# A change to a kernel

A Trainium2 kernel in raw Bass. Each change is traced through the code before it is run; then its result is given, and at the end why.

## The inputs

From the reference program:

~~~python
kernel_name = 'mk_vit_tower_cls_d2_tok_img256_r4_d49b25'
~~~

The reference program's inputs, by name, type and shape:

~~~text
x: float32 [32, 3, 64, 64]
cls_tok: float32 [1, 1, 64]
L0_tok_W: float32 [64, 768]
L0_tok_b: float32 [64]
L0_attn_W_qk: float32 [2, 64, 64]
L0_attn_b_qk: float32 [2, 64]
L0_attn_W_v: float32 [64, 64]
L0_attn_b_v: float32 [64]
L0_attn_gamma: float32 [64]
L0_attn_beta: float32 [64]
L0_ffn_W_fx: float32 [64, 512]
L0_ffn_b_fx: float32 [512]
L0_ffn_W_x: float32 [64, 512]
L0_ffn_b_x: float32 [512]
L0_ffn_W_slice: float32 [64, 64]
L0_ffn_b_slice: float32 [64]
L0_ffn_W_q: float32 [64, 64]
L0_ffn_W_k: float32 [64, 64]
L0_ffn_W_v: float32 [64, 64]
L0_ffn_W_out: float32 [512, 64]
L0_ffn_b_out: float32 [64]
L0_ffn_temperature: float32 [1, 8, 1, 1]
L1_attn_Wq: float32 [64, 64]
L1_attn_Wk: float32 [64, 64]
L1_attn_Wv: float32 [64, 64]
L1_attn_Wo: float32 [64, 64]
L1_ffn_gate_w: float32 [64, 16]
L1_ffn_gate_b: float32 [16]
L1_ffn_w1: float32 [16, 64, 128]
L1_ffn_w2: float32 [16, 64, 128]
L1_ffn_w3: float32 [16, 128, 64]
~~~

## The kernel

This version passes the check below. Parts that the changes do not touch are left out, as marked.

~~~python
from contextlib import ExitStack
import concourse.bass as bass
from concourse import mybir
F32 = mybir.dt.float32
F32R = mybir.dt.float32r
ALU = mybir.AluOpType
ACT = mybir.ActivationFunctionType
AX_X = mybir.AxisListType.X
EPS = 1e-5
def vit_tower_kernel(nc, x, cls_tok, tok_W, tok_b, a0_W_qk, a0_b_qk, a0_W_v, a0_b_v, a0_gamma, a0_beta,
                     f0_W_fx, f0_b_fx, f0_W_x, f0_b_x, f0_W_slice, f0_b_slice, f0_W_q, f0_W_k, f0_W_v,
                     f0_W_out, f0_b_out, f0_temperature, a1_Wq, a1_Wk, a1_Wv, a1_Wo,
                     f1_gate_w, f1_gate_b, f1_w1, f1_w2, f1_w3, out):
    B, C, IMG, _ = x.shape
    D = cls_tok.shape[2]
    PATCH = 16
    HP = IMG // PATCH
    N = HP * HP + 1
    G = 6
    R = G * N
    NT = -(-B // G)
    TP = NT * R
    T = B * N
    H = f0_temperature.shape[1]
    HH = H // 2
    S = f0_W_slice.shape[1]
    E, _, HID = f1_w1.shape
    A = D + 1
    HALF = T // 2
    XC = HALF // N
    FIRST = (512 // R) * R
# ... lines 32 to 37 stand in the diff
    with ExitStack() as ctx:
        def sb(name, shape, dt=F32):
            return ctx.enter_context(nc.sbuf_tensor(name, shape, dt))
        def sem(name):
            return ctx.enter_context(nc.semaphore(name))
        bank = [ctx.enter_context(nc.psum_tensor(f"bank{i}", [128, 512], F32)) for i in range(8)]
        region = sb("region", [128, 2 * G * H * S])
# ... lines 45 to 51 left out
        zx = region[0:R, :].rearrange("p (a i n) -> p a i n", a=2, i=G)
# ... lines 53 to 66 left out
        wout = sb("wout", [128, HH, D])
        bout = sb("bout", [D, 1])
        temp = sb("temp", [A, H])
        l1q = sb("l1q", [D, D])
        l1k = sb("l1k", [D, D])
# ... lines 72 to 79 stand in the diff
        imgmask = sb("imgmask", [R, G])
        same = sb("same", [R, R])
# ... lines 82 to 88 stand in the diff
        wvT = sb("wvT", [128, D])
        rtemp = sb("rtemp", [A, H])
        ws = sb("ws", [A, H * S])
        qT = sb("qT", [128, HH, A])
        kT = sb("kT", [128, HH, A])
        gram = sb("gram", [A, H, A])
        wvo = sb("wvo", [128, HH, D])
# ... lines 96 to 99 left out
        hT0 = sb("hT0", [D, TP])
        h = sb("h", [R, NT, D])
        musum = sb("musum", [R, NT])
# ... lines 103 to 109 stand in the diff
        kmax = sb("kmax", [D, B])
        ksum = sb("ksum", [D, B])
        krec = sb("krec", [D, B])
        kexp = sb("kexp", [D, T])
        smT = sb("smT", [D, TP])
        q0T = sb("q0T", [D, TP])
        qsT = sb("qsT", [D, TP])
# ... lines 117 to 120 left out
        mv = sb("mv", [D, 2])
        bnl = sb("bnl", [D, 1])
        bnr = sb("bnr", [D, 1])
        bna = sb("bna", [D, 1])
        bnm = sb("bnm", [D, 1])
# ... lines 126 to 132 stand in the diff
        sexp = sb("sexp", [R, 2, H, S])
        sw = sb("sw", [R, 4, H, S])
        neps = sb("neps", [R, 2, H, S])
        nrec = sb("nrec", [R, 2, H, S])
        sn = sb("sn", [R, 4, H, S])
        mm = sb("mm", [R, 2, H, R])
        lg = sb("lg", [128, 2, H, S])
        fe = sb("fe", [128, 2, G // 2, H, S])
        umax = sb("umax", [128, NT, G // 2, H])
# ... lines 142 to 148 stand in the diff
        gmax = sb("gmax", [R, NT])
        gd = sb("gd", [R, NT, E])
        ge = sb("ge", [R, NT, E])
        gc = sb("gc", [R, NT, E])
        gr = sb("gr", [R, NT])
        gs1 = sb("gs1", [R, NT, E])
# ... lines 155 to 174 stand in the diff
            xv = x.rearrange("b c (hp i) w -> c b hp (i w)", hp=HP)
            sp.dma_start(tokw[:, :], tok_W).then_inc(s["tokw_in"], 16)
# ... lines 177 to 184 stand in the diff
            full = NT - 1
            sp.dma_start(ov[0:full * R, :].rearrange("(t p) d -> p t d", p=R), xn[:, 0:full, :]).then_inc(s["stored"], 16)
            sp.dma_start(ov[full * R:T, :], xn[0:rows[full], full, :]).then_inc(s["stored"], 16)
            sp.wait_ge(s["stored"], 32)
# ... lines 189 to 201 left out
        def _(act):
# ... lines 203 to 210 left out
            def evac(dst, src):
                return nc.scalar.activation(dst, src, ACT.Copy)
# ... lines 213 to 221 left out
            nc.scalar.activation(qT[:, :, :], bank[4][:, 0:HH * A].rearrange("p (k d) -> p k d", k=HH), ACT.Copy,
                                 scale=float(D) ** -0.5).then_inc(s["ab_sb"], 1)
# ... lines 224 to 228 left out
            for i in range(2):
                evac(gram[:, i::2, :],
                     bank[i][0:A, 0:HH * A].rearrange("p (k d) -> p k d", k=HH)).then_inc(s["gram_sb"], 1)
            act.wait_ge(s["vo_ps"], 1)
            for i in range(2):
                evac(vo[:, :].rearrange("p (h d) -> p h d", h=H)[:, i::2, :],
                     bank[6 + i][0:A, 0:HH * D].rearrange("p (k d) -> p k d", k=HH)).then_inc(s["vo_sb"], 1)
            act.wait_ge(s["l1_ps"], 1)
            evac(g1[:, :], bank[4][0:D, 0:D]).then_inc(s["l1_sb"], 1)
            evac(l1oT[:, :], bank[4][0:D, D:2 * D]).then_inc(s["l1_sb"], 1)
            act.wait_ge(s["l1b_ps"], 1)
            evac(vo1[:, :], bank[5][0:D, 0:D]).then_inc(s["l1b_sb"], 1)
            for k in range(0, NCH, 2):
# ... lines 242 to 245 left out
                evac(pixT[:, 0, :], bank[0][:, :]).then_inc(s["pix_even"], 1)
            act.wait_ge(s["tok_ps"], NCH)
            for j in range(HP):
                nc.scalar.activation(
# ... lines 250 to 262 stand in the diff
            for i in range(2):
                act.wait_ge(s["q_ps"], i + 1)
                evac(q0T[:, i * HALF:(i + 1) * HALF], bank[2 + i][0:D, 0:HALF]).then_inc(s["q_sb"], 1)
            act.wait_ge(s["v_ps"], 1)
            evac(v0[:, :, :], bank[4][0:R, 0:NT * D].rearrange("p (t d) -> p t d", t=NT)).then_inc(s["v_sb"], 1)
            act.wait_ge(s["k_sub"], 2)
# ... lines 269 to 278 stand in the diff
                    n = 2 * hd + i
                    act.wait_ge(s["t1_ps"], n + 1)
                    evac(t1[:, hd, i * HALF:(i + 1) * HALF], bank[n % 4][0:A, 0:HALF]).then_inc(s["t1_even"], 1)
            def slice_exp(t):
# ... lines 283 to 285 left out
                nc.scalar.activation(sexp[0:rows[t], t % 2], sexp[0:rows[t], t % 2], ACT.Exp).then_inc(s["s_exp"], 1)
            def norm_eps(t):
                act.wait_ge(s["n_ps"], t + 1)
                if t >= 2:
                    act.wait_ge(s["n_rec"], t - 1)
                nc.scalar.activation(neps[0:rows[t], t % 2],
                                     bank[4][0:rows[t], :].rearrange("p (h g) -> p h g", h=H), ACT.Identity,
                                     bias=EPSC[0:rows[t], 0:1]).then_inc(s["n_eps"], 1)
            def spread_z(t):
                act.wait_ge(s["z_ps"], t + 1)
# ... lines 296 to 314 stand in the diff
                        act.wait_ge(s["r_ps"], t - 1)
                    nc.scalar.activation(fe[:, t % 2, p], lg[:, u % 2], ACT.Exp).then_inc(s["u_exp"], 1)
            def r_out(t):
                act.wait_ge(s["r_ps"], t + 1)
                if t >= 2:
                    act.wait_ge(s["p_ps"], t - 1)
                evac(rT[:, t % 2, :, 0:rows[t]],
                     bank[3][:, 0:HH * R].rearrange("p (k r) -> p k r", k=HH)[:, :, 0:rows[t]]).then_inc(s["r_sb"], 1)
            def o_out(t):
                act.wait_ge(s["o_ps"], t + 1)
# ... lines 325 to 341 stand in the diff
                act.wait_ge(s["t_ps"], i + 1)
                evac(qsT[:, i * HALF:(i + 1) * HALF], bank[i][0:D, 0:HALF]).then_inc(s["t_sb"], 1)
# ... lines 344 to 354 stand in the diff
                    act.wait_ge(s["e_hid"], n - 1)
                nc.scalar.activation(silu[:, n % 2, :], bank[n % 2][:, 0:HALF], ACT.Silu).then_inc(s["e_silu"], 1)
            act.wait_ge(s["e_out"], 2 * E)
            for i in range(2):
                evac(hT0[:, i * HALF:(i + 1) * HALF], bank[6 + i][0:D, 0:HALF]).then_inc(s["e_outT"], 1)
        @block.gpsimd
        def _(pool):
# ... lines 362 to 372 left out
            def link(ins):
                made[0] += 1
                ins.then_inc(s["const"], 1)
                pool.wait_ge(s["const"], made[0])
# ... lines 377 to 379 left out
            link(nc.gpsimd.memset(ident[:, :], 0.0))
            select(ident[:, :], [[-1, 128]], 0, 1, ALU.not_equal, 1.0)
            link(nc.gpsimd.memset(xT[D:A, :], 1.0))
            link(nc.gpsimd.memset(hT0[:, T:TP], 0.0))
            link(nc.gpsimd.memset(e64[:, 0:D], 0.0))
            link(nc.gpsimd.memset(e64[:, D:A], 1.0))
            link(nc.gpsimd.memset(smT[:, T:TP], 0.0))
# ... lines 387 to 392 stand in the diff
            same3 = same[:, :].rearrange("p (i n) -> p i n", i=G)
            link(nc.gpsimd.memset(same[:, :], 1.0))
            select(same3, [[-N, G], [0, N]], 0, 1, ALU.is_ge, 0.0)
            select(same3, [[N, G], [0, N]], N - 1, -1, ALU.is_ge, 0.0)
            causal3 = causal[:, :].rearrange("p (i n) -> p i n", i=G)
            for l in range(N):
# ... lines 399 to 404 left out
            for t in range(0, NT, 2):
                pool.wait_ge(s["v_sb"], 1)
                if t >= 2:
                    pool.wait_ge(s["lam_ps"], t - 1)
                nc.gpsimd.tensor_tensor(vexp[:, 0], v0[:, t:t + 1, :].to_broadcast([R, G, D]),
                                        imgmask[:, :].unsqueeze(2).to_broadcast([R, G, D]), ALU.mult).then_inc(s["vexp_p"], 1)
            def weights(t):
# ... lines 412 to 415 left out
                rt = rows[t]
                nc.gpsimd.tensor_tensor(sw[0:rt, t % 4], sexp[0:rt, t % 2],
                                        srec[0:rt, t, :].unsqueeze(2).to_broadcast([rt, H, S]), ALU.mult).then_inc(s["s_w"], 1)
            def normed(t):
                pool.wait_ge(s["n_rec"], t + 1)
                pool.wait_ge(s["s_w"], t + 1)
                if t >= 4:
                    pool.wait_ge(s["l_ps"], sum(pairs[0:t - 3]))
                    pool.wait_ge(s["snT_ps"], t - 3)
# ... lines 425 to 434 stand in the diff
                return nc.vector.tensor_copy(dst, src)
            dve.wait_ge(s["f0_in"], 16 * 16)
            nc.vector.tensor_scalar(rtemp[:, :], temp[:, :], 0.1, 5.0, ALU.max, ALU.min).then_inc(s["rt"], 1)
            dve.wait_ge(s["rt"], 1)
            nc.vector.reciprocal(rtemp[:, :], rtemp[:, :]).then_inc(s["rt"], 1)
            dve.wait_ge(s["rt"], 2)
            dve.wait_ge(s["ws_ps"], 1)
            for i in range(2):
                nc.vector.tensor_tensor(ws[:, :].rearrange("p (h g) -> p h g", h=H)[:, i::2, :],
# ... lines 444 to 450 stand in the diff
                if k >= 2:
                    dve.wait_ge(s["tok_ps"], k - 1)
                cp(pixT[:, 1, :], bank[1][:, :]).then_inc(s["pix_odd"], 1)
            dve.wait_ge(s["small_in"], 5 * 16)
            cp(hT0[:, 0:T].rearrange("p (b n) -> p b n", n=N)[:, :, 0:1],
               cls[:, 0:1].unsqueeze(1).to_broadcast([D, B, 1])).then_inc(s["tok_sb"], 1)
            dve.wait_ge(s["htm_ps"], 1)
            cp(h[:, :, :], bank[3][0:R, 0:NT * D].rearrange("p (t d) -> p t d", t=NT)).then_inc(s["h_upd"], 1)
            def layernorm(k):
                dve.wait_ge(s["h_upd"], k + 1)
                nc.vector.tensor_reduce(musum[:, :], h[:, :, :], AX_X, ALU.add).then_inc(s["ln_sum"], 1)
                dve.wait_ge(s["ln_sum"], k + 1)
                nc.vector.scalar_tensor_tensor(out=xc[:, :, :], in0=musum[:, :].unsqueeze(2).to_broadcast([R, NT, D]),
# ... lines 464 to 469 stand in the diff
                dve.wait_ge(s["ln_ps"], k + 1)
                cp(xT[0:D, FIRST:TP], bank[7][0:D, 0:TP - FIRST]).then_inc(s["ln_xT"], 1)
            layernorm(0)
            for i in range(2):
                dve.wait_ge(s["k_ps"], i + 1)
                nc.vector.tensor_reduce(kmax[:, i * XC:(i + 1) * XC], bank[i][0:D, 0:HALF].rearrange("p (b n) -> p b n", n=N),
                                        AX_X, ALU.max).then_inc(s["k_max"], 1)
                dve.wait_ge(s["k_max"], i + 1)
                nc.vector.tensor_tensor(kexp[:, i * HALF:(i + 1) * HALF].rearrange("p (b n) -> p b n", n=N),
                                        bank[i][0:D, 0:HALF].rearrange("p (b n) -> p b n", n=N),
                                        kmax[:, i * XC:(i + 1) * XC].unsqueeze(2).to_broadcast([D, XC, N]),
                                        ALU.subtract).then_inc(s["k_sub"], 1)
            dve.wait_ge(s["k_exp"], 1)
            kv = kexp[:, :].rearrange("p (b n) -> p b n", n=N)
            nc.vector.tensor_reduce(ksum[:, :], kv, AX_X, ALU.add).then_inc(s["k_sum"], 1)
            dve.wait_ge(s["k_sum"], 1)
            nc.vector.reciprocal(krec[:, :], ksum[:, :]).then_inc(s["k_rec"], 1)
            dve.wait_ge(s["k_rec"], 1)
            nc.vector.tensor_tensor(smT[:, 0:T].rearrange("p (b n) -> p b n", n=N), kv,
                                    krec[:, :].unsqueeze(2).to_broadcast([D, B, N]), ALU.mult).then_inc(s["k_sm"], 1)
            for t in range(NT + 1):
                if t < NT and t % 2:
                    dve.wait_ge(s["v_sb"], 1)
                    if t >= 2:
                        dve.wait_ge(s["lam_ps"], t - 1)
                    nc.vector.tensor_tensor(vexp[:, 1], v0[:, t:t + 1, :].to_broadcast([R, G, D]),
                                            imgmask[:, :].unsqueeze(2).to_broadcast([R, G, D]), ALU.mult).then_inc(s["vexp_d"], 1)
                if t >= 1:
                    dve.wait_ge(s["lam_ps"], t)
# ... lines 499 to 504 stand in the diff
            nc.vector.tensor_tensor(bnm[:, :], mv[:, 0:1], bna[:, :], ALU.mult).then_inc(s["bn_m"], 1)
            dve.wait_ge(s["bn_m"], 1)
            nc.vector.tensor_tensor(bnc[:, :], beta[:, :], bnm[:, :], ALU.subtract).then_inc(s["bn_c"], 1)
            dve.wait_ge(s["q_sb"], 2)
# ... lines 509 to 520 left out
            def residual(k, ps):
                nc.vector.tensor_tensor(h[:, :, :], h[:, :, :], ps[0:R, 0:NT * D].rearrange("p (t d) -> p t d", t=NT),
                                        ALU.add).then_inc(s["h_upd"], 1)
# ... lines 524 to 532 left out
            def slice_softmax(t):
                rt = rows[t]
                ps = bank[0][0:rt, :].rearrange("p (h g) -> p h g", h=H)
# ... lines 536 to 542 left out
            def slice_sum(t):
                rt = rows[t]
                dve.wait_ge(s["s_exp"], t + 1)
                nc.vector.tensor_reduce(ssum[0:rt, t, :], sexp[0:rt, t % 2], AX_X, ALU.add).then_inc(s["s_sum"], 1)
                dve.wait_ge(s["s_sum"], t + 1)
                nc.vector.reciprocal(srec[0:rt, t, :], ssum[0:rt, t, :]).then_inc(s["s_rec"], 1)
            def norm_rec(t):
# ... lines 550 to 552 left out
                nc.vector.reciprocal(nrec[0:rows[t], t % 2], neps[0:rows[t], t % 2]).then_inc(s["n_rec"], 1)
            def mask_pairs(ps_sem, dst, sb_sem, t, used):
                rt = rows[t]
                dve.wait_ge(ps_sem, t + 1)
                if t >= 2:
                    dve.wait_ge(used, t - 1)
                for i in range(2):
                    nc.vector.tensor_tensor(
# ... lines 561 to 570 stand in the diff
                    if u >= 2:
# ... lines 572 to 579 stand in the diff
                    dve.wait_ge(s["u_sum"], u + 1)
                    nc.vector.reciprocal(urec[:, t % 2, :, p], usum[:, t % 2, p, :]).then_inc(s["u_rec"], 1)
            def scale_weights(t):
                np_ = pairs[t]
                dve.wait_ge(s["et_ps"], t + 1)
                dve.wait_ge(s["u_rec"], sum(pairs[0:t + 1]))
                if t >= 2:
                    dve.wait_ge(s["r_ps"], t - 1)
                for i in range(2):
                    for j in range(2):
                        src, dst = (slice(a * S, (a + 1) * S) for a in (i, j))
                        def view(a):
                            return a.rearrange("p k (q i n) -> p k q i n", q=G // 2, i=2)[:, :, 0:np_, j, :]
                        nc.vector.tensor_tensor(
                            view(etx[dst, t % 2, i::2, :]),
                            view(bank[1][src, 0:HH * R].rearrange("p (k r) -> p k r", k=HH)),
                            urec[dst, t % 2, i::2, 0:np_].unsqueeze(3).to_broadcast([S, HH, np_, N]),
                            ALU.mult).then_inc(s["et_sb"], 1)
            for i in range(NT + 3):
                if i < NT:
# ... lines 600 to 614 stand in the diff
            mask_attention(1, None)
# ... lines 616 to 621 stand in the diff
                ins.then_inc(s["g_step"], 1)
                dve.wait_ge(s["g_step"], steps[0])
            gps = bank[3][0:R, 0:NT * E].rearrange("p (t e) -> p t e", t=NT)
            def over(a):
                return a[:, :].unsqueeze(2).to_broadcast([R, NT, E])
            ranks = rev[:, :].unsqueeze(1).to_broadcast([R, NT, E])
            dve.wait_ge(s["g_ps"], 1)
            step(nc.vector.tensor_reduce(gmax[:, :], gps, AX_X, ALU.max))
            nc.vector.tensor_tensor(gd[:, :, :], gps, over(gmax), ALU.subtract).then_inc(s["g_sub"], 1)
            dve.wait_ge(s["g_sub"], 1)
# ... lines 632 to 640 left out
            step(nc.vector.tensor_tensor(gs2[:, :, :], gs1[:, :, :], gs2[:, :, :], ALU.add))
            dve.wait_ge(s["g_exp"], 1)
            step(nc.vector.tensor_tensor(gw[:, :, :], gs2[:, :, :], ge[:, :, :], ALU.mult))
            step(nc.vector.tensor_reduce(gr[:, :], gw[:, :, :], AX_X, ALU.add))
# ... lines 645 to 652 stand in the diff
                nc.vector.tensor_tensor(hid[:, n % 2, :], silu[:, n % 2, :], bank[2 + n % 2][:, 0:HALF], ALU.mult).then_inc(s["e_hid"], 1)
                dve.wait_ge(s["e_hid"], n + 1)
                dve.wait_ge(s["db_ps"], n + 1)
                if n >= 2:
                    dve.wait_ge(s["e_out"], n - 1)
                nc.vector.tensor_tensor(hidw[:, n % 2, :], hid[:, n % 2, :], bank[4 + n % 2][:, 0:HALF], ALU.mult).then_inc(s["e_w"], 1)
            dve.wait_ge(s["e_fin"], 1)
            nc.vector.tensor_tensor(xn[:, :, :], h[:, :, :], bank[0][0:R, 0:NT * D].rearrange("p (t d) -> p t d", t=NT),
                                    ALU.add).then_inc(s["e_res"], 1)
        @block.tensor
        def _(pe):
            def mm_(o, l, r, start=True, stop=True):
                return nc.tensor.matmul(o, l, r, start=start, stop=stop)
            def tr(o, i, n):
                return nc.tensor.transpose(o, i, ident[0:n, 0:n])
            pe.wait_ge(s["const"], CONSTS)
# ... lines 669 to 727 left out
            def layernorm(k):
                pe.wait_ge(s["ln_xn"], k + 1)
                for t in range(NT):
                    b_, c0 = (6, t * R) if t < NT - 1 else (7, 0)
# ... lines 732 to 761 left out
            def attention(left, right, k):
                for t in range(NT):
                    b_, c0 = (0, t * R) if t < NT - 1 else (1, 0)
# ... lines 765 to 774 left out
            for hd in range(H):
                for i in range(2):
# ... lines 777 to 780 left out
                    mm_(bank[n % 4][0:A, 0:HALF], gram[:, hd, :], xT[:, i * HALF:(i + 1) * HALF]).then_inc(s["t1_ps"], 1)
# ... lines 782 to 785 left out
            def slice_logits(t):
# ... lines 787 to 790 left out
                mm_(bank[0][0:rows[t], :], xT[:, slots(t)], ws[:, :]).then_inc(s["s_ps"], 1)
            def norms(t):
                rt = rows[t]
                pe.wait_ge(s["s_w"], t + 1)
                if t >= 3:
                    pe.wait_ge(s["o_sb"], t - 2)
                mm_(bank[4][0:rt, :], same[0:rt, 0:rt], sw[0:rt, t % 4].rearrange("p h g -> p (h g)")).then_inc(s["n_ps"], 1)
            def token_products(t):
# ... lines 799 to 804 stand in the diff
                last.then_inc(s["m_ps"], 1)
            def z(t):
# ... lines 807 to 839 stand in the diff
            def project_values(t):
                if t + 3 < NT:
# ... lines 842 to 845 left out
                    pe.wait_ge(s["vo_sb2"], t)
                mm_(bank[0][0:rows[t], :], xT[:, slots(t)], vo[:, :]).then_inc(s["vo_ps2"], 1)
# ... lines 848 to 854 stand in the diff
                        last = mm_(bank[3][half, c0:c0 + 2 * N], fe[:, t % 2, p, hd, :], etx[:, t % 2, hd, p * 2 * N:(p + 1) * 2 * N])
                last.then_inc(s["r_ps"], 1)
            def products_back(t):
                rt = rows[t]
# ... lines 859 to 865 stand in the diff
                pe.wait_ge(s["p_sb"], 2 * (t + 1))
                pe.wait_ge(s["vo_sb2"], t + 1)
                pe.wait_ge(s["n_eps"], min(t + 3, NT))
                for hd in range(H):
# ... lines 870 to 891 stand in the diff
            last.then_inc(s["ot_ps"], 1)
            layernorm(2)
            for i in range(2):
                mm_(bank[i][0:D, 0:HALF], g1[:, :], xT[0:D, i * HALF:(i + 1) * HALF]).then_inc(s["t_ps"], 1)
            for t in range(NT):
                last = mm_(bank[4][0:R, t * D:(t + 1) * D], xT[0:D, t * R:(t + 1) * R], vo1[:, :])
            last.then_inc(s["v_ps"], 1)
            pe.wait_ge(s["t_sb"], 2)
            attention(xT, qsT, 1)
            pe.wait_ge(s["v_sb"], 2)
            for t in range(NT):
                last = mm_(bank[5][0:R, t * D:(t + 1) * D], att[:, t, :], vt1[:, t, :])
            last.then_inc(s["ao_ps"], 1)
            layernorm(3)
# ... lines 906 to 918 stand in the diff
                mm_(bank[6 + i][0:D, 0:HALF], w3[:, e, :], hidw[:, n % 2, :], e == 0, e == E - 1).then_inc(s["e_out"], 1)
            for n in range(2 * E):
                e, i = divmod(n, 2)
                cols = slice(i * HALF, (i + 1) * HALF)
# ... lines 923 to 936 stand in the diff
            pe.wait_ge(s["e_outT"], 2)
            for t in range(NT):
                last = tr(bank[0][0:R, t * D:(t + 1) * D], hT0[:, t * R:(t + 1) * R], D)
            last.then_inc(s["e_fin"], 1)
# ... lines 941 to 957 left out
    for i, (shape, dtype) in enumerate(_OUTS):
# ... lines 959 to 964 left out
~~~

## The check

Each version is built for the chip and then run in the instruction-level simulator with its race detector on. The run must end, and the outputs must be finite and agree with the reference within bounds. A version can fail by a data race, a semaphore race, a deadlock, NaN or inf, wrong values, a read of memory that it has not written, or a refusal by the build. The simulator fills memory that was never written with NaN and refuses most reads of bytes that still belong to an earlier tile. The race detector takes semaphore waits and drains, with what follows from them, as order. Queue order serves between TensorE's matmuls and transposes, except in the row-tile case below; on another engine it does not order a compute instruction's write after an earlier compute instruction's read, whatever the distance. It also counts as data races, when nothing orders them, two engines on one PSUM bank and 32-partition quadrant, reads included; two matmuls from different row tiles of one tiling mode into one bank and quadrant; and two Pool instructions in which different Q7 cores both read or both write the same 16 partitions, the cores being counted from each operand's start partition. A wait on an engine's compute instruction covers its earlier compute instructions. Most reads of SBUF or PSUM bytes last written under another tensor's name are refused, padding included.

## Change 1, to the kernel above

~~~diff
--- before.py
+++ after.py
@@ -32,6 +32,7 @@
     IH = 8
     NCH = C * PATCH // IH
     assert D == 64 and S == 64 and B * HP == 128 and R <= 128 and HID == 128 and C == 3
+    LOW = 32
     rows = [min(G, B - t * G) * N for t in range(NT)]
     imgs = [min(G, B - t * G) for t in range(NT)]
     pairs = [n // 2 for n in imgs]
@@ -72,8 +73,6 @@
         l1v = sb("l1v", [D, D])
         l1o = sb("l1o", [D, D])
         gate_a = sb("gate_a", [A, E])
-        w1 = sb("w1", [D, E, HID])
-        w2 = sb("w2", [D, E, HID])
         w3 = sb("w3", [HID, E, D])
         ident = sb("ident", [128, 128])
         EPSC = sb("eps_col", [128, 1])
@@ -82,7 +81,7 @@
         causal = sb("causal", [R, R])
         e64 = sb("e64", [A, A])
         rev = sb("rev", [R, E])
-        pick = sb("pick", [E, E], F32R)
+        pick = sb("pick", [LOW + E, E], F32R)
         tokwT = sb("tokwT", [128, NCH, D])
         wfxT = sb("wfxT", [128, HH, A])
         wxT = sb("wxT", [128, HH, A])
@@ -103,7 +102,8 @@
         xc = sb("xc", [R, NT, D])
         sq = sb("sq", [R, NT, D])
         vsum = sb("vsum", [R, NT])
-        lnv = sb("lnv", [R, NT])
+        std = sb("std", [R, NT])
+        spare = sb("spare", [1, 1])
         rstd = sb("rstd", [R, NT])
         xn = sb("xn", [R, NT, D])
         xT = sb("xT", [A, TP])
@@ -126,7 +126,6 @@
         bnc = sb("bnc", [D, 1])
         att = sb("att", [R, NT, R])
         vt1 = sb("vt1", [R, NT, D])
-        t1 = sb("t1", [A, H, TP])
         smax = sb("smax", [R, NT, H])
         ssum = sb("ssum", [R, NT, H])
         srec = sb("srec", [R, NT, H])
@@ -142,7 +141,7 @@
         usum = sb("usum", [128, 2, G // 2, H])
         urec = sb("urec", [128, 2, H, G // 2])
         etx = sb("etx", [128, 2, H, R])
-        snT = sb("snT", [128, 4, HH, R])
+        snT = sb("snT", [128, 2, HH, R])
         rT = sb("rT", [128, 2, HH, R])
         pT = sb("pT", [R, 2, H, R])
         vox = sb("vox", [R, 2, H, D])
@@ -155,20 +154,25 @@
         gd2 = sb("gd2", [R, NT, E])
         gs2 = sb("gs2", [R, NT, E])
         gw = sb("gw", [R, NT, E])
-        dispT = [sb(f"dispT{i}", [E, TP], F32R) for i in range(2)]
+        dispT = sb("dispT", [LOW + E, TP], F32R)
+        with ExitStack() as early:
+            w1, w2 = (early.enter_context(nc.sbuf_tensor(n, [2 * D, E, HID], F32)) for n in ("w1", "w2"))
+            t1 = early.enter_context(nc.sbuf_tensor("t1", [A, H, TP], F32))
+        w1l, w2l, w1h, w2h = (sb(n, [2 * D, E, HID], F32R) for n in ("w1l", "w2l", "w1h", "w2h"))
+        xS = sb("xS", [2 * D, TP], F32R)
         names = """x_in0 x_in1 x_in2 tokw_in a0_in f0_in l1_in moe_in small_in const
             tokwT_ps tokwT_sb re_even re_odd pix_ps pix_even pix_odd tok_ps tok_sb htm_ps h_upd
             wT_ps wT_sb ab_ps ab_sb gram_ps gram_sb ws_ps ws_sb rt wvo_ps wvo_sb vo_ps vo_sb l1_ps l1_sb l1b_ps l1b_sb
-            ln_sum ln_cen ln_sq ln_var ln_log ln_rstd ln_xn ln_ps ln_xT
-            k_ps q_ps v_ps k_max k_sub k_exp k_sum k_rec k_sm q_sb v_sb sm_ps sm_sb vexp_d vexp_p lam_ps bn_st bn_mv bn_log
+            ln_sum ln_cen ln_sq ln_var ln_std ln_rstd ln_xn ln_ps ln_xT
+            k_ps q_ps v_ps k_max k_sub k_exp k_sum k_rec k_sm q_sb v_sb sm_ps sm_sb vexp_d vexp_p lam_ps bn_st bn_mv bn_std
             bn_rstd bn_a bn_m bn_c q_scaled at_ps at_sb ao_ps
             t1_ps t1_even t1_odd s_ps s_max s_sub s_exp s_sum s_rec s_w n_ps n_eps n_rec s_n m_ps m_sb z_ps z_sb snT_ps snT_sb
             l_ps u_max u_sub u_exp u_sum u_rec et_ps et_sb r_ps r_sb p_ps p_sb vo_ps2 vo_sb2 o_ps o_sb ot_ps
             t_ps t_sb
-            g_ps g_max g_sub g_exp g_step g_disp d_ps d_sb d_lo e1_ps e2_ps db_ps e_silu e_hid e_w e_out e_outT e_fin
+            w_hi w_lo x_hi x_lo g_ps g_max g_sub g_exp g_step g_disp d_ps d_sb d_lo e1_ps e2_ps db_ps e_silu e_hid e_w e_out e_outT e_fin
             e_res stored""".split()
         s = {n: sem(n) for n in names}
-        CONSTS = 19 + N + E
+        CONSTS = 20 + N + E
         block = ctx.enter_context(nc.Block())
         @block.sync
         def _(sp):
@@ -177,8 +181,9 @@
             for c in range(C):
                 for b0 in range(0, B, B // 4):
                     sp.dma_start(xin[b0 * HP:(b0 + B // 4) * HP, c, :], xv[c, b0:b0 + B // 4]).then_inc(s[f"x_in{c}"], 16)
-            sp.dma_start(w1[:, :, :], f1_w1.rearrange("e d f -> d e f")).then_inc(s["moe_in"], 16)
-            sp.dma_start(w2[:, :, :], f1_w2.rearrange("e d f -> d e f")).then_inc(s["moe_in"], 16)
+            for half in (slice(0, D), slice(D, 2 * D)):
+                sp.dma_start(w1[half, :, :], f1_w1.rearrange("e d f -> d e f")).then_inc(s["moe_in"], 16)
+                sp.dma_start(w2[half, :, :], f1_w2.rearrange("e d f -> d e f")).then_inc(s["moe_in"], 16)
             sp.dma_start(w3[:, :, :], f1_w3.rearrange("e f d -> f e d")).then_inc(s["moe_in"], 16)
             sp.wait_ge(s["e_res"], 1)
             ov = out.rearrange("b n d -> (b n) d")
@@ -250,13 +255,15 @@
                     hT0[:, 0:T].rearrange("p (b n) -> p b n", n=N)[:, :, 1 + j::HP],
                     bank[2][0:D, j * B * HP:(j + 1) * B * HP].rearrange("p (b a) -> p b a", a=HP),
                     ACT.Identity, bias=tokb[:, 0:1]).then_inc(s["tok_sb"], 1)
+            def tables(function):
+                nc.scalar.activation(spare[:, :], EPSC[0:1, 0:1], function)
             def layernorm(k):
+                tables(ACT.Sqrt)
                 act.wait_ge(s["ln_cen"], k + 1)
                 nc.scalar.activation(sq[:, :, :], xc[:, :, :], ACT.Square).then_inc(s["ln_sq"], 1)
                 act.wait_ge(s["ln_var"], k + 1)
-                nc.scalar.activation(lnv[:, :], vsum[:, :], ACT.Ln, bias=EPSC[0:R, 0:1], scale=1.0 / D).then_inc(s["ln_log"], 1)
-                act.wait_ge(s["ln_log"], k + 1)
-                nc.scalar.activation(rstd[:, :], lnv[:, :], ACT.Exp, scale=-0.5).then_inc(s["ln_rstd"], 1)
+                nc.scalar.activation(std[:, :], vsum[:, :], ACT.Sqrt, bias=EPSC[0:R, 0:1], scale=1.0 / D).then_inc(s["ln_std"], 1)
+                tables(ACT.Exp)
                 act.wait_ge(s["ln_ps"], k + 1)
                 evac(xT[0:D, 0:FIRST], bank[6][0:D, 0:FIRST]).then_inc(s["ln_xT"], 1)
             layernorm(0)
@@ -269,10 +276,9 @@
             nc.scalar.activation(kexp[:, :], kexp[:, :], ACT.Exp).then_inc(s["k_exp"], 1)
             act.wait_ge(s["sm_ps"], 1)
             evac(sm[:, :, :], bank[5][0:R, 0:NT * D].rearrange("p (t d) -> p t d", t=NT)).then_inc(s["sm_sb"], 1)
+            tables(ACT.Sqrt)
             act.wait_ge(s["bn_mv"], 1)
-            nc.scalar.activation(bnl[:, :], mv[:, 1:2], ACT.Ln, bias=EPSC[0:D, 0:1]).then_inc(s["bn_log"], 1)
-            act.wait_ge(s["bn_log"], 1)
-            nc.scalar.activation(bnr[:, :], bnl[:, :], ACT.Exp, scale=-0.5).then_inc(s["bn_rstd"], 1)
+            nc.scalar.activation(bnl[:, :], mv[:, 1:2], ACT.Sqrt, bias=EPSC[0:D, 0:1]).then_inc(s["bn_std"], 1)
             layernorm(1)
             for hd in range(0, H, 2):
                 for i in range(2):
@@ -296,19 +302,21 @@
                 if t >= 2:
                     act.wait_ge(s["l_ps"], sum(pairs[0:t - 1]))
                 for i in range(imgs[t]):
-                    nc.scalar.activation(zx[0:rows[t], t % 2, i, :], bank[3][0:rows[t], :], ACT.Copy,
+                    nc.scalar.activation(zx[0:rows[t], t % 2, i, :], bank[7][0:rows[t], :], ACT.Copy,
                                          scale=imgmask[0:rows[t], i:i + 1]).then_inc(s["z_sb"], 1)
             def slices_T(t):
                 act.wait_ge(s["snT_ps"], t + 1)
-                evac(snT[:, t % 4, :, 0:rows[t]],
+                if t >= 2:
+                    act.wait_ge(s["p_ps"], t - 1)
+                evac(snT[:, t % 2, :, 0:rows[t]],
                      bank[3][:, 0:HH * R].rearrange("p (k r) -> p k r", k=HH)[:, :, 0:rows[t]]).then_inc(s["snT_sb"], 1)
             def values(t):
                 act.wait_ge(s["vo_ps2"], t + 1)
                 if t >= 2:
                     act.wait_ge(s["o_ps"], t - 1)
                 evac(vox[0:rows[t], t % 2], bank[0][0:rows[t], :].rearrange("p (h d) -> p h d", h=H)).then_inc(s["vo_sb2"], 1)
-            def slice_attention_exp(t):
-                for p in range(pairs[t]):
+            def slice_attention_exp(t, p):
+                if 0 <= t < NT and p < pairs[t]:
                     u = sum(pairs[0:t]) + p
                     act.wait_ge(s["u_sub"], u + 1)
                     if t >= 2:
@@ -325,17 +333,22 @@
                 nc.scalar.activation(hT0[:, t * R:t * R + rows[t]], bank[4][0:D, 0:rows[t]], ACT.Identity,
                                      bias=bout[:, 0:1]).then_inc(s["o_sb"], 1)
             for i in range(NT + 3):
+                if 0 <= i - 1 < NT:
+                    norm_eps(i - 1)
+                if i >= 3:
+                    slices_T(i - 3)
                 if i < NT:
                     slice_exp(i)
+                if i >= 3:
+                    values(i - 3)
+                slice_attention_exp(i - 2, 0)
+                if i >= 3:
+                    r_out(i - 3)
+                slice_attention_exp(i - 2, 1)
                 if 0 <= i - 1 < NT:
-                    norm_eps(i - 1)
                     spread_z(i - 1)
-                    slices_T(i - 1)
-                if 0 <= i - 2 < NT:
-                    slice_attention_exp(i - 2)
-                if 0 <= i - 3 < NT:
-                    values(i - 3)
-                    r_out(i - 3)
+                slice_attention_exp(i - 2, 2)
+                if i >= 3:
                     o_out(i - 3)
             layernorm(2)
             for i in range(2):
@@ -344,11 +357,14 @@
             act.wait_ge(s["v_ps"], 2)
             evac(vt1[:, :, :], bank[4][0:R, 0:NT * D].rearrange("p (t d) -> p t d", t=NT)).then_inc(s["v_sb"], 1)
             layernorm(3)
+            act.wait_ge(s["w_hi"], 2)
+            evac(xS[0:D, 0:FIRST], bank[6][0:D, 0:FIRST]).then_inc(s["x_hi"], 1)
+            evac(xS[0:D, FIRST:TP], bank[7][0:D, 0:TP - FIRST]).then_inc(s["x_hi"], 1)
             act.wait_ge(s["g_sub"], 1)
             nc.scalar.activation(ge[:, :, :], gd[:, :, :], ACT.Exp).then_inc(s["g_exp"], 1)
             act.wait_ge(s["d_ps"], 1)
-            evac(dispT[0][:, 0:FIRST], bank[4][0:E, 0:FIRST]).then_inc(s["d_sb"], 1)
-            evac(dispT[0][:, FIRST:TP], bank[5][0:E, 0:TP - FIRST]).then_inc(s["d_sb"], 1)
+            evac(dispT[0:E, 0:FIRST], bank[4][0:E, 0:FIRST]).then_inc(s["d_sb"], 1)
+            evac(dispT[0:E, FIRST:TP], bank[5][0:E, 0:TP - FIRST]).then_inc(s["d_sb"], 1)
             for n in range(2 * E):
                 act.wait_ge(s["e1_ps"], n + 1)
                 if n >= 2:
@@ -387,6 +403,7 @@
             link(nc.gpsimd.memset(q0T[:, T:TP], 0.0))
             link(nc.gpsimd.memset(qsT[:, T:TP], 0.0))
             link(nc.gpsimd.memset(EPSC[:, :], EPS))
+            link(nc.gpsimd.memset(dispT[0:LOW, :], 0.0))
             link(nc.gpsimd.memset(imgmask[:, :], 1.0))
             select(imgmask[:, :], [[-N, G]], 0, 1, ALU.is_ge, 0.0)
             select(imgmask[:, :], [[N, G]], N - 1, -1, ALU.is_ge, 0.0)
@@ -425,10 +442,17 @@
                 rt = rows[t]
                 nc.gpsimd.tensor_tensor(sn[0:rt, t % 4], sw[0:rt, t % 4], nrec[0:rt, t % 2], ALU.mult).then_inc(s["s_n"], 1)
             for i in range(NT + 1):
+                if i >= 1:
+                    normed(i - 1)
                 if i < NT:
                     weights(i)
-                if i >= 1:
-                    normed(i - 1)
+            pool.wait_ge(s["m_ps"], NT)
+            pool.wait_ge(s["moe_in"], 5 * 16)
+            for wi, hi in ((w1, w1h), (w2, w2h)):
+                nc.gpsimd.tensor_copy(hi[:, :, :], wi[:, :, :]).then_inc(s["w_hi"], 1)
+            for j, (wi, hi, lo) in enumerate(((w1, w1h, w1l), (w2, w2h, w2l))):
+                pool.wait_ge(s["w_hi"], j + 1)
+                nc.gpsimd.tensor_tensor(lo[:, :, :], wi[:, :, :], hi[:, :, :].bitcast(F32), ALU.subtract).then_inc(s["w_lo"], 1)
         @block.vector
         def _(dve):
             def cp(dst, src):
@@ -444,7 +468,7 @@
                                         bank[2 + 5 * i][0:A, 0:HH * S].rearrange("p (k g) -> p k g", k=HH),
                                         rtemp[:, i::2].unsqueeze(2).to_broadcast([A, HH, S]), ALU.mult).then_inc(s["ws_sb"], 1)
             dve.wait_ge(s["const"], CONSTS)
-            nc.vector.tensor_copy(pick[:, :], ident[0:E, 0:E]).then_inc(s["rt"], 1)
+            nc.vector.tensor_tensor(pick[:, :], ident[0:LOW + E, 0:E], ident[0:LOW + E, LOW:LOW + E], ALU.add).then_inc(s["rt"], 1)
             for k in range(1, NCH, 2):
                 reorder(k, dve, cp, s["re_odd"])
                 dve.wait_ge(s["pix_ps"], k + 1)
@@ -464,6 +488,8 @@
                                                scalar=-1.0 / D, in1=h[:, :, :], op0=ALU.mult, op1=ALU.add).then_inc(s["ln_cen"], 1)
                 dve.wait_ge(s["ln_sq"], k + 1)
                 nc.vector.tensor_reduce(vsum[:, :], sq[:, :, :], AX_X, ALU.add).then_inc(s["ln_var"], 1)
+                dve.wait_ge(s["ln_std"], k + 1)
+                nc.vector.reciprocal(rstd[:, :], std[:, :]).then_inc(s["ln_rstd"], 1)
                 dve.wait_ge(s["ln_rstd"], k + 1)
                 nc.vector.tensor_tensor(xn[:, :, :], xc[:, :, :], rstd[:, :].unsqueeze(2).to_broadcast([R, NT, D]),
                                         ALU.mult).then_inc(s["ln_xn"], 1)
@@ -499,6 +525,8 @@
                     nc.vector.bn_stats(stats[:, t - 1, :], bank[(t - 1) % 4][0:D, 0:imgs[t - 1] * D]).then_inc(s["bn_st"], 1)
             dve.wait_ge(s["bn_st"], NT)
             nc.vector.bn_aggr(mv[:, :], stats[:, :, :].rearrange("p t s -> p (t s)")).then_inc(s["bn_mv"], 1)
+            dve.wait_ge(s["bn_std"], 1)
+            nc.vector.reciprocal(bnr[:, :], bnl[:, :]).then_inc(s["bn_rstd"], 1)
             dve.wait_ge(s["bn_rstd"], 1)
             nc.vector.tensor_tensor(bna[:, :], gamma[:, :], bnr[:, :], ALU.mult).then_inc(s["bn_a"], 1)
             dve.wait_ge(s["bn_a"], 1)
@@ -561,10 +589,10 @@
                         dst[0:rt, t % 2, i::2, 0:rt],
                         bank[1 + i][0:rt, 0:HH * R].rearrange("p (k r) -> p k r", k=HH)[:, :, 0:rt],
                         same[0:rt, 0:rt].unsqueeze(1).to_broadcast([rt, HH, rt]), ALU.mult).then_inc(sb_sem, 1)
-            def slice_attention_softmax(t):
-                for p in range(pairs[t]):
+            def slice_attention_softmax(t, p):
+                if 0 <= t < NT and p < pairs[t]:
                     u = sum(pairs[0:t]) + p
-                    ps = bank[5 + u % 3][:, :].rearrange("p (h g) -> p h g", h=H)
+                    ps = bank[5 + u % 2][:, :].rearrange("p (h g) -> p h g", h=H)
                     dve.wait_ge(s["l_ps"], u + 1)
                     nc.vector.tensor_reduce(umax[:, t, p, :], ps, AX_X, ALU.max).then_inc(s["u_max"], 1)
                     dve.wait_ge(s["u_max"], u + 1)
@@ -572,8 +600,8 @@
                         dve.wait_ge(s["u_exp"], u - 1)
                     nc.vector.tensor_tensor(lg[:, u % 2], ps, umax[:, t, p, :].unsqueeze(2).to_broadcast([128, H, S]),
                                             ALU.subtract).then_inc(s["u_sub"], 1)
-            def slice_attention_sum(t):
-                for p in range(pairs[t]):
+            def slice_attention_sum(t, p):
+                if 0 <= t < NT and p < pairs[t]:
                     u = sum(pairs[0:t]) + p
                     dve.wait_ge(s["u_exp"], u + 1)
                     nc.vector.tensor_reduce(usum[:, t % 2, p, :], fe[:, t % 2, p], AX_X, ALU.add).then_inc(s["u_sum"], 1)
@@ -600,15 +628,20 @@
                     slice_softmax(i)
                 if 0 <= i - 1 < NT:
                     norm_rec(i - 1)
-                    mask_pairs(s["m_ps"], mm, s["m_sb"], i - 1, s["z_ps"])
+                if i >= 3:
+                    scale_weights(i - 3)
+                slice_attention_softmax(i - 2, 0)
                 if i < NT:
                     slice_sum(i)
-                if 0 <= i - 2 < NT:
-                    slice_attention_softmax(i - 2)
-                    slice_attention_sum(i - 2)
-                if 0 <= i - 3 < NT:
-                    scale_weights(i - 3)
+                slice_attention_softmax(i - 2, 1)
+                slice_attention_sum(i - 2, 0)
+                if i >= 3:
                     mask_pairs(s["p_ps"], pT, s["p_sb"], i - 3, s["o_ps"])
+                slice_attention_softmax(i - 2, 2)
+                slice_attention_sum(i - 2, 1)
+                slice_attention_sum(i - 2, 2)
+                if i < NT:
+                    mask_pairs(s["m_ps"], mm, s["m_sb"], i, s["z_ps"])
             dve.wait_ge(s["ot_ps"], 1)
             residual(1, bank[5])
             layernorm(2)
@@ -616,6 +649,9 @@
             dve.wait_ge(s["ao_ps"], 2)
             residual(2, bank[5])
             layernorm(3)
+            dve.wait_ge(s["x_hi"], 2)
+            nc.vector.tensor_tensor(xS[D:2 * D, 0:FIRST], bank[6][0:D, 0:FIRST], xS[0:D, 0:FIRST].bitcast(F32), ALU.subtract).then_inc(s["x_lo"], 1)
+            nc.vector.tensor_tensor(xS[D:2 * D, FIRST:TP], bank[7][0:D, 0:TP - FIRST], xS[0:D, FIRST:TP].bitcast(F32), ALU.subtract).then_inc(s["x_lo"], 1)
             steps = [0]
             def step(ins):
                 steps[0] += 1
@@ -645,8 +681,8 @@
             step(nc.vector.reciprocal(gr[:, :], gr[:, :]))
             nc.vector.tensor_tensor(gw[:, :, :], gw[:, :, :], over(gr), ALU.mult).then_inc(s["g_disp"], 1)
             dve.wait_ge(s["d_sb"], 2)
-            nc.vector.tensor_tensor(dispT[1][:, 0:FIRST], bank[4][0:E, 0:FIRST], dispT[0][:, 0:FIRST].bitcast(F32), ALU.subtract).then_inc(s["d_lo"], 1)
-            nc.vector.tensor_tensor(dispT[1][:, FIRST:TP], bank[5][0:E, 0:TP - FIRST], dispT[0][:, FIRST:TP].bitcast(F32), ALU.subtract).then_inc(s["d_lo"], 1)
+            nc.vector.tensor_tensor(dispT[LOW:LOW + E, 0:FIRST], bank[4][0:E, 0:FIRST], dispT[0:E, 0:FIRST].bitcast(F32), ALU.subtract).then_inc(s["d_lo"], 1)
+            nc.vector.tensor_tensor(dispT[LOW:LOW + E, FIRST:TP], bank[5][0:E, 0:TP - FIRST], dispT[0:E, FIRST:TP].bitcast(F32), ALU.subtract).then_inc(s["d_lo"], 1)
             for n in range(2 * E):
                 dve.wait_ge(s["e_silu"], n + 1)
                 dve.wait_ge(s["e2_ps"], n + 1)
@@ -799,6 +835,8 @@
                 rt = rows[t]
                 if t >= 3:
                     pe.wait_ge(s["p_sb"], 2 * (t - 2))
+                elif t >= 1:
+                    pe.wait_ge(s["m_sb"], 2 * t)
                 for hd in range(H):
                     c0 = hd // 2 * R
                     last = mm_(bank[1 + hd % 2][0:rt, c0:c0 + rt], t1[:, hd, slots(t)], xT[:, slots(t)])
@@ -807,33 +845,33 @@
                 rt = rows[t]
                 pe.wait_ge(s["s_n"], t + 1)
                 pe.wait_ge(s["m_sb"], 2 * (t + 1))
-                if t >= 3:
-                    pe.wait_ge(s["r_sb"], t - 2)
+                if t >= 1:
+                    pe.wait_ge(s["z_sb"], sum(imgs[0:t]))
                 for hd in range(H):
-                    last = mm_(bank[3][0:rt, hd * S:(hd + 1) * S], mm[0:rt, t % 2, hd, 0:rt], sn[0:rt, t % 4, hd, :])
+                    last = mm_(bank[7][0:rt, hd * S:(hd + 1) * S], mm[0:rt, t % 2, hd, 0:rt], sn[0:rt, t % 4, hd, :])
                 last.then_inc(s["z_ps"], 1)
             def slices_T(t):
                 rt = rows[t]
-                pe.wait_ge(s["z_sb"], sum(imgs[0:t + 1]))
+                if t >= 1:
+                    pe.wait_ge(s["r_sb"], t)
                 for k in range(HH):
                     last = tr(bank[3][:, k * R:k * R + rt], sn[0:rt, t % 4, 2 * k:2 * k + 2, :].rearrange("p h g -> p (h g)"), rt)
                 last.then_inc(s["snT_ps"], 1)
-            def logits(t):
-                rt = rows[t]
-                pe.wait_ge(s["z_sb"], sum(imgs[0:t + 1]))
-                for p in range(pairs[t]):
+            def logits(t, p):
+                if 0 <= t < NT and p < pairs[t]:
+                    rt = rows[t]
+                    pe.wait_ge(s["z_sb"], sum(imgs[0:t + 1]))
                     u = sum(pairs[0:t]) + p
-                    if u >= 3:
-                        pe.wait_ge(s["u_sub"], u - 2)
+                    if u >= 2:
+                        pe.wait_ge(s["u_sub"], u - 1)
                     for hd in range(H):
                         for j in range(2):
-                            last = mm_(bank[5 + u % 3][j * S:(j + 1) * S, hd * S:(hd + 1) * S],
+                            last = mm_(bank[5 + u % 2][j * S:(j + 1) * S, hd * S:(hd + 1) * S],
                                        zx[0:rt, t % 2, 2 * p + j, hd * S:(hd + 1) * S], sn[0:rt, t % 4, hd, :])
                     last.then_inc(s["l_ps"], 1)
             def weights_T(t):
                 rt = rows[t]
-                if t + 1 < NT:
-                    pe.wait_ge(s["m_sb"], 2 * (min(t + 2, NT - 1) + 1))
+                pe.wait_ge(s["m_sb"], 2 * min(t + 3, NT))
                 for k in range(HH):
                     last = tr(bank[1][:, k * R:k * R + rt], sw[0:rt, t % 4, 2 * k:2 * k + 2, :].rearrange("p h g -> p (h g)"), rt)
                 last.then_inc(s["et_ps"], 1)
@@ -848,7 +886,7 @@
             def r(t):
                 pe.wait_ge(s["et_sb"], 4 * (t + 1))
                 pe.wait_ge(s["u_exp"], sum(pairs[0:t + 1]))
-                pe.wait_ge(s["snT_sb"], min(t + 3, NT))
+                pe.wait_ge(s["snT_sb"], t + 1)
                 for p in range(pairs[t]):
                     for hd, (k, half) in enumerate(heads):
                         c0 = k * R + p * 2 * N
@@ -859,7 +897,7 @@
                 pe.wait_ge(s["r_sb"], t + 1)
                 for hd, (k, half) in enumerate(heads):
                     c0 = k * R
-                    last = mm_(bank[1 + hd % 2][0:rt, c0:c0 + rt], snT[half, t % 4, k, 0:rt], rT[half, t % 2, k, 0:rt])
+                    last = mm_(bank[1 + hd % 2][0:rt, c0:c0 + rt], snT[half, t % 2, k, 0:rt], rT[half, t % 2, k, 0:rt])
                 last.then_inc(s["p_ps"], 1)
             def output(t):
                 rt = rows[t]
@@ -870,22 +908,27 @@
                     last = mm_(bank[4][0:D, 0:rt], vox[0:rt, t % 2, hd, :], pT[0:rt, t % 2, hd, 0:rt], hd == 0, hd == H - 1)
                 last.then_inc(s["o_ps"], 1)
             for i in range(NT + 3):
+                if 0 <= i - 1 < NT:
+                    norms(i - 1)
                 if i < NT:
                     slice_logits(i)
-                if 0 <= i - 1 < NT:
-                    token_products(i - 1)
-                    norms(i - 1)
-                    z(i - 1)
-                if 0 <= i - 2 < NT:
-                    logits(i - 2)
-                if 0 <= i - 1 < NT:
-                    slices_T(i - 1)
-                if 0 <= i - 3 < NT:
+                if i >= 3:
                     weights_T(i - 3)
+                    slices_T(i - 3)
+                logits(i - 2, 0)
+                if i >= 3:
                     project_values(i - 3)
                     r(i - 3)
+                logits(i - 2, 1)
+                if 0 <= i - 1 < NT:
+                    z(i - 1)
+                if i >= 3:
                     products_back(i - 3)
+                logits(i - 2, 2)
+                if i >= 3:
                     output(i - 3)
+                if i < NT:
+                    token_products(i)
             pe.wait_ge(s["o_sb"], NT)
             for t in range(NT):
                 last = tr(bank[5][0:R, t * D:(t + 1) * D], hT0[:, t * R:(t + 1) * R], D)
@@ -906,13 +949,15 @@
             for t in range(NT):
                 last = mm_(bank[3][0:R, t * E:(t + 1) * E], xT[:, t * R:(t + 1) * R], gate_a[:, :])
             last.then_inc(s["g_ps"], 1)
-            pe.wait_ge(s["moe_in"], 3 * 16)
+            pe.wait_ge(s["moe_in"], 5 * 16)
             pe.wait_ge(s["g_disp"], 1)
             for t in range(NT):
                 b_, c0 = (4, t * R) if t < NT - 1 else (5, 0)
                 last = tr(bank[b_][0:E, c0:c0 + R], gw[:, t, :], R)
             last.then_inc(s["d_ps"], 1)
             pe.wait_ge(s["rt"], 3)
+            pe.wait_ge(s["w_lo"], 2)
+            pe.wait_ge(s["x_lo"], 2)
             def down(n):
                 e, i = divmod(n, 2)
                 pe.wait_ge(s["e_w"], n + 1)
@@ -923,14 +968,15 @@
                 if n >= 2:
                     pe.wait_ge(s["e_silu"], n - 1)
                     pe.wait_ge(s["e_hid"], n - 1)
-                mm_(bank[n % 2][:, 0:HALF], w1[:, e, :], xT[0:D, cols]).then_inc(s["e1_ps"], 1)
-                mm_(bank[2 + n % 2][:, 0:HALF], w2[:, e, :], xT[0:D, cols]).then_inc(s["e2_ps"], 1)
+                mm_(bank[n % 2][:, 0:HALF], w1h[:, e, :], xS[:, cols], True, False)
+                mm_(bank[n % 2][:, 0:HALF], w1l[:, e, :], xS[:, cols], False, True).then_inc(s["e1_ps"], 1)
+                mm_(bank[2 + n % 2][:, 0:HALF], w2h[:, e, :], xS[:, cols], True, False)
+                mm_(bank[2 + n % 2][:, 0:HALF], w2l[:, e, :], xS[:, cols], False, True).then_inc(s["e2_ps"], 1)
                 if n == 0:
                     pe.wait_ge(s["d_lo"], 2)
                 if n >= 2:
                     pe.wait_ge(s["e_w"], n - 1)
-                mm_(bank[4 + n % 2][:, 0:HALF], pick[:, e:e + 1].to_broadcast([E, HID]), dispT[0][:, cols], True, False)
-                mm_(bank[4 + n % 2][:, 0:HALF], pick[:, e:e + 1].to_broadcast([E, HID]), dispT[1][:, cols], False, True).then_inc(s["db_ps"], 1)
+                mm_(bank[4 + n % 2][:, 0:HALF], pick[:, e:e + 1].to_broadcast([LOW + E, HID]), dispT[:, cols]).then_inc(s["db_ps"], 1)
                 if n >= 1:
                     down(n - 1)
             down(2 * E - 1)
~~~

### Trace

1. Hunks in order.
- `LOW = 32`; `w1`, `w2` leave the D-row list; `pick` becomes [LOW+E, E].
- `lnv` becomes `std`, and `spare` is new.
- `t1` moves; `snT` goes from 4 to 2 slots.
- `dispT` becomes one [LOW+E, TP] tensor. An `early` stack holds `w1`, `w2`, `t1`; after it come `w1l w2l w1h w2h xS`.
- New semaphores are `ln_std`, `bn_std`, `w_hi`, `w_lo`, `x_hi`, `x_lo`. `CONSTS` rises by 1 and `moe_in` to 5 DMAs.
- ScalarE: `tables`, Sqrt in `layernorm` and batch norm, z read from bank 7, `slices_T` gated by `p_ps`, loop reordered, `xS` high copies from banks 6 and 7, `dispT` rows 0:E.
- Pool: one memset, `normed` before `weights`, high and low weight splits.
- VectorE: `pick` add, two reciprocals, logits banks 5 and 6, reordered loop, `xS` low parts, `dispT` low rows.
- TensorE: new waits and order, z in bank 7, split F32R matmuls.

2. Sizes. B*HP is 128 and R <= 128, so with HP=4: N=17, B=32, R=102, NT=6, TP=612, T=544, HALF=272, FIRST=510. H*S=512 gives H=8. `rows` is 102 five times and then 34; `pairs` is 3,3,3,3,3,1.

3. Overlay. With w = E*512 bytes per partition, and assuming the freed space is handed out again in order, `w1l` and `w2l` land on `w1` and `w2`, while `w1h`, `w2h`, `xS` land on `t1` (19584 bytes). Does anything still use `t1`? Pool holds `pool.wait_ge(s["m_ps"], NT)`, and the last `t1` read is `token_products(5)`, which gives the sixth `m_ps`. ScalarE writes `xS` only after `w_hi` 2, which follows that wait. The in-place `lo` writes read `wi` under its own name in the same instruction, and the earlier copy from `w1` is covered by `pool.wait_ge(s["w_hi"], j + 1)`. The overlay is ordered. Space shrinks through `snT` (3264 bytes less), so no sum is needed.

4. Constants and arrivals. One added memset through `link` gives 20 + N + E. The five moe DMAs give 80, which both Pool and TensorE await with `5 * 16`.

5. `pick` is ident[0:48, 0:E] plus ident[0:48, 32:32+E] (48 for E=16), which puts ones at rows e and 32+e. `dispT` rows E:32 are zero from the memset, so one matmul adds high and low parts. ScalarE overwrites rows 0:E after `d_ps`, behind TensorE's `const` wait. The arithmetic holds.

6. Weight product: `w1h` times [x_hi; x_lo] plus `w1l` times the same gives (w_hi + w_lo)(x_hi + x_lo). K is 128, N is 272, and start/stop are True,False then False,True. TensorE waits `w_lo` 2 and `x_lo` 2. Operands are legal: each VectorE subtract has one PSUM input.

7. Pipeline by hand.
- i=0: `slice_logits(0)`, then `token_products(0)`. VectorE ends the trip with mask(0), so `m_sb` is 2.
- i=1: `norms(0)`, `z(0)` with `m_sb` 2, then `token_products(1)` behind `m_sb` 2.
- i=2: `logits(0,0)` and `logits(0,1)`. `z(1)` needs `m_sb` 4, posted by VectorE at the end of its i=1. `logits(0,2)` needs `u_sub` 1. ScalarE's `spread_z(1)` stands before exp(0,2), matching TensorE's order.
- i=3: `weights_T(0)` needs `m_sb` 6, posted at the end of VectorE's i=2. `r(0)` needs `snT_sb` 1, and ScalarE's `slices_T(0)` comes early. `output(0)` needs `n_eps` 3, and `norm_eps(2)` opens ScalarE's i=3. `token_products(3)` needs `p_sb` 2.
- i=8: `weights_T(5)` needs `m_sb` 12, posted at i=5.
No cycle shows in the printed waits. Lines 787-790, 842-845 and 859-860 are left out.

8. Banks in the loop. Is bank 4 free for `norms(1)` while ScalarE reads it for `norm_eps(0)`? `norms(1)` waits `s_w` 2, and Pool now runs `normed(0)`, which waits `n_rec` 1, before `weights(1)`; that follows the epsilon read. Bank 7 is rewritten by `z(t)` only after `z_sb` counts all spreads of t-1. Bank 3 alternates under `snT_sb` and `r_sb`. `snT` slot t%2 waits `p_ps` t-1. These close.

9. `spare`. In `layernorm` the Sqrt write precedes Square; `ln_var` follows VectorE's wait on `ln_sq`, which covers it before the Exp write. Before batch norm, `tables(ACT.Sqrt)` is followed by `bn_mv`, `bnl`, then another `tables(ACT.Sqrt)`, so two ScalarE writes of `spare` have queue order alone between them. Whether the detector objects to write after write on one queue is not stated, so this stays secondary.

10. `xS` high copies. ScalarE after `layernorm(3)`: waits `ln_ps` 4, reads bank 6 into `xT`, waits `w_hi` 2, then reads bank 6 and `evac(xS[0:D, FIRST:TP], bank[7][0:D, 0:TP - FIRST])`. VectorE's `layernorm(3)` also waits `ln_ps` 4 and then runs `cp(xT[0:D, FIRST:TP], bank[7][0:D, 0:TP - FIRST])`. Both read bank 7, partitions 0-63, quadrants 0 and 1. What orders them? VectorE's copy posts `ln_xT`, but ScalarE never waits on `ln_xT` here. `w_hi` comes from Pool, behind `m_ps`, `moe_in` and the earlier waits in Pool's queue, all of which concern work that can be long past. `ln_ps` precedes both reads. VectorE's `x_hi` wait comes after its own copy, so it gives no reverse order.

11. Could a later wait settle it? ScalarE's next wait is `g_sub`, after the bank 7 read. No path joins the two reads. The Trainium skill's PSUM page says ScalarE-read with VectorE-read on one bank and quadrant raises the collision, so being two reads does not excuse it.

12. The neighbouring accesses are clean: VectorE's low subtracts read banks 6 and 7 behind `dve.wait_ge(s["x_hi"], 2)`, after both ScalarE reads. In the fourth layernorm bank 6 itself was read only by ScalarE. The `dispT` pair follows the same pattern with `d_sb` 2.

13. Weighing: overlay, counts, split arithmetic and loop order hold on the printed lines. The unordered bank 7 reads by ScalarE and VectorE after the fourth layernorm exist on every schedule as a missing order, and `spare` is a weaker candidate of the same class. The forecast is a data race on PSUM bank 7.

Verdict before the run: it fails with a data race (chance of passing: 10 in 100).

### Result

The version was refused by the build.

~~~text
AssertionError: memset: ap has dtype dt.float32r, which MEMSET cannot write (the compiler back end fails NEFF generation with NCC_IXCG864, an ISA check); memset a float32 bitcast of the access pattern instead, ap.bitcast(dt.float32), which fills it with the constant's float32 bits (a float32r matmul truncates the low 12 mantissa bits of whatever the tile holds)
  line 1007, in kernel: vit_tower_kernel(nc, *args)
  line 376, in vit_tower_kernel: @block.gpsimd
  line 406, in _: link(nc.gpsimd.memset(dispT[0:LOW, :], 0.0))
~~~

## Trying a fix

The message says that MEMSET cannot write an access pattern of dtype float32r, and names `link(nc.gpsimd.memset(dispT[0:LOW, :], 0.0))`. The change set this off: it declares `dispT` as F32R and adds that memset for the rows between E and LOW, which the single `pick` matmul also reads. Step 5 counted on those zeros without looking at the dtype. The repair has to keep the zeros, and a memset can name the bytes as float32 instead of float32r; a bitcast does so, and zero has the same bits. No other printed memset names an F32R tensor. The build stopped before step 10's missing order could show: ScalarE's `xS` copy and VectorE's `cp` both read bank 7. Waiting for all eight `ln_xT` increments, two per layernorm, supplies that order.

~~~diff
--- before.py
+++ after.py
@@ -359,4 +359,5 @@
             layernorm(3)
             act.wait_ge(s["w_hi"], 2)
+            act.wait_ge(s["ln_xT"], 8)
             evac(xS[0:D, 0:FIRST], bank[6][0:D, 0:FIRST]).then_inc(s["x_hi"], 1)
             evac(xS[0:D, FIRST:TP], bank[7][0:D, 0:TP - FIRST]).then_inc(s["x_hi"], 1)
@@ -404,5 +405,5 @@
             link(nc.gpsimd.memset(qsT[:, T:TP], 0.0))
             link(nc.gpsimd.memset(EPSC[:, :], EPS))
-            link(nc.gpsimd.memset(dispT[0:LOW, :], 0.0))
+            link(nc.gpsimd.memset(dispT[0:LOW, :].bitcast(F32), 0.0))
             link(nc.gpsimd.memset(imgmask[:, :], 1.0))
             select(imgmask[:, :], [[-N, G]], 0, 1, ALU.is_ge, 0.0)
~~~

The bitcast keeps the bytes and the `link` count, so `CONSTS` still fits. The new ScalarE wait is met by its own four copies and VectorE's four, none of which depends on `x_hi`, so it cannot deadlock, and no later `ln_xT` increment exists. What remains is what the refusal hid: the two queue-ordered writes of `spare` around batch norm, the reordered loop's waits, some behind left-out lines, and the float32r operands. These keep the odds near even. Chance of passing: 50 in 100.

The patched version failed with a data race.

~~~text
RaceCondition: Single-core race (core 0)
WRITE(spare) without proper synchronization with prior op WRITE(spare) which is Activation instruction #51, but this WRITE is only synchronized with Activation instructions through #50.
Prior Instruction I-156 : ACT Activation out=[dt.float32@spare_set:[[1, 1], [1, 1]]] in=[dt.float32@eps_col_set:[[1, 1], [1, 1]], 0, 1, 0] func=ActivationFunctionType.Sqrt 
Current Instruction I-159 : ACT Activation out=[dt.float32@spare_set:[[1, 1], [1, 1]]] in=[dt.float32@eps_col_set:[[1, 1], [1, 1]], 0, 1, 0] func=ActivationFunctionType.Sqrt 
~~~

### A second try, on top of the first

The run shows that the first patch did its part: the build accepts the bitcast memset, and a fault that the refusal hid now appears, the one that step 9 held as secondary. The message names two Sqrt writes of `spare`, I-156 and I-159, the later ordered only through Activation instruction #50 while the earlier is #51. They are `tables(ACT.Sqrt)` before batch norm and the call that opens `layernorm(1)`. Between them ScalarE waits only for `bn_mv`, which VectorE posts from work that follows nothing later than the `sm` copy. One repair is to complete the first write before the second. A wait for `bn_std` 1 after the `bnl` activation does so, since it covers ScalarE's earlier instructions; both preloads stay. Inside `layernorm`, `ln_var` already gives this order through `ln_sq`.

~~~diff
--- before.py
+++ after.py
@@ -280,4 +280,5 @@
             act.wait_ge(s["bn_mv"], 1)
             nc.scalar.activation(bnl[:, :], mv[:, 1:2], ACT.Sqrt, bias=EPSC[0:D, 0:1]).then_inc(s["bn_std"], 1)
+            act.wait_ge(s["bn_std"], 1)
             layernorm(1)
             for hd in range(0, H, 2):
~~~

The wait needs only ScalarE's own activation just before it, so it cannot deadlock, and `bn_std` rises once. It places the first `spare` write before the second. Other pairs of `spare` writes have a cross-engine wait between them that follows a later ScalarE instruction. The reordered slice loop and the split matmuls have not been reached by the run so far; their printed waits close by hand, but several waits stand in left-out lines, which is the main risk. Chance of passing: 64 in 100.

The patched version passed the check.

The run confirms the bitcast memset and the `bn_std` wait, which cures the repeated write; the patched version was not run on a chip. The `ln_xT` wait was not tested alone, so the bank 7 race stays unproven. It also holds back the bank 6 copy, which needs no such order: placed between the two `xS` copies it would hold back only the bank 7 read. The `bn_std` wait holds ScalarE until its own activation completes. No printed line reads `spare`, so no printed value depends on the order of its two writes; the wait makes the order that the check asks for.

## Why change 1 failed

The deciding rule comes from the message: the builder checks a memset's output dtype as the instruction is created. Before the change `dispT` was already F32R, a pair of [E, TP] tensors without padding rows, and its printed float32r writes came from `tensor_tensor` and the activation in `evac`. The second rule is the race detector's: two ScalarE writes of one element need the order of a semaphore wait or a drain, for queue order does not serve.

On a chip. The build refuses this version, so no program exists and nothing reaches a chip.

The trace in hindsight. Step 5 closed with "The arithmetic holds", checking values and order but assuming the instruction legal. Step 4 only counted the same memset toward `20 + N + E`, and step 6 tested legality for the matmul and subtract operands alone. Setting `F32R` in the `dispT` declaration beside the new memset would have raised the question: every other printed Pool memset whose declaration is printed targets an F32 tensor.

Step 13 ranked a run-time race first, though a build refusal precedes every run. Step 7 counts lines 859-860 among those left out, but the diff prints them, with `pe.wait_ge(s["r_sb"], t + 1)` first. Step 9 found the repeated write of `spare` but left it secondary; the first try's run reported it. The race of steps 10 and 11 was never run without the added `ln_xT` wait, so no run confirms or refutes it. The patched version passed with that wait in place.

To carry over. When a change adds a memset, or turns a tensor into float32r, check the dtype of the memset's output against what MEMSET may write before tracing values or order. Zero padding in a float32r tile cannot come from a memset of its float32r access pattern; another writer or the float32 bitcast that the message names serves. Order two ScalarE writes of one element by a semaphore wait or a drain, or by what follows from them, even where nobody reads the element.
